# A change to a kernel

A Trainium2 kernel in raw Bass. Each change is traced through the code before it is run; then its result is given, and at the end why.

## The inputs

From the reference program:

~~~python
kernel_name = 'mk_dlrm_tower_d1_rec_r8_a4c6dd'
~~~

The reference program's inputs, by name, type and shape:

~~~text
dense_ctx: float32 [2048, 16]
ids: int32 [2048, 16]
tbl_0: float32 [1000, 16]
tbl_1: float32 [1250, 16]
tbl_2: float32 [125000, 16]
tbl_3: float32 [12500, 16]
tbl_4: float32 [1250, 16]
tbl_5: float32 [1250, 16]
tbl_6: float32 [12500, 16]
tbl_7: float32 [125000, 16]
tbl_8: float32 [12500, 16]
tbl_9: float32 [1000, 16]
tbl_10: float32 [125000, 16]
tbl_11: float32 [12500, 16]
tbl_12: float32 [12500, 16]
tbl_13: float32 [125000, 16]
tbl_14: float32 [125000, 16]
tbl_15: float32 [1000, 16]
r_x0: float32 [2048, 39, 16]
W_top1: float32 [272, 512]
b_top1: float32 [512]
W_top2: float32 [512, 256]
b_top2: float32 [256]
W_top3: float32 [256, 1]
L0_rec_w: float32 [16, 16, 16]
L0_rec_alpha: float32 [624, 16]
L0_rec_hv: float32 [16, 16, 1]
~~~

## The kernel

This version passes the check below. Parts that the changes do not touch are left out, as marked.

~~~python
import concourse.bass as bass
from concourse import mybir
from contextlib import ExitStack
F32 = mybir.dt.float32
BF16 = mybir.dt.bfloat16
I32 = mybir.dt.int32
F16 = mybir.dt.float16
ALU = mybir.AluOpType
ACT = mybir.ActivationFunctionType
AX = mybir.AxisListType
P = 128
B = 2048
NT, D = 16, 16
NE = NT * D
F, H, K = 39, 16, 16
NW = 8
N1, N2 = 512, 256
SUB = 2
W = SUB * P
STEPS = B // W
LOOPS = (STEPS - 2) // 2
NXR, NSC = 5, 2
NOH = 4
QUADS = H // 4
PB = 5 * QUADS
HALF = PB // 2
X3 = 3 * F
VOCAB = [1000, 1250, 125000, 12500, 1250, 1250, 12500, 125000, 12500, 1000, 125000, 12500, 12500, 125000, 125000, 1000]
DENSE_PAIRS = [(0, 1), (9, 15)]
DENSE = [t for pair in DENSE_PAIRS for t in pair]
NPAIR, NDENSE = len(DENSE_PAIRS), len(DENSE)
GATHERED = [t for t in range(NT) if t not in DENSE]
NG = len(GATHERED) * D
VP = 125
CHUNKS = {t: VOCAB[t] // VP for t in DENSE}
CHUNK0 = {t: sum(CHUNKS[v] for v in DENSE[:n]) for n, t in enumerate(DENSE)}
NCH = sum(CHUNKS.values())
NA = 5
WINDOW = [min((NE * f) // F, NE - NW) for f in range(F)]
def meets(tables):
    return [c for c in range(3) if any((WINDOW[f] + i) // D in tables for f in range(16 * c, min(16 * c + 16, F)) for i in range(NW))]
# ... lines 42 to 51 stand in the diff
            return ctx.enter_context(nc.sbuf_tensor(name, shape, dt))
        def sem(name):
            return ctx.enter_context(nc.semaphore(name))
# ... lines 55 to 67 stand in the diff
        idx_flat = sb("idx_flat", [P, NDENSE * B // P], I32)
        idx_flat16 = sb("idx_flat16", [P, NDENSE * B // P], F16)
        idx = sb("idx", [VP, NDENSE, B], F16)
# ... lines 71 to 89 stand in the diff
        x_parts = sb("x_parts", [P, SUB, H, X3], BF16)
        x_part = [x_parts[:, :, :, n * F:(n + 1) * F] for n in range(3)]
        x_rest = sb("x_rest", [P, SUB, H, F])
        x_t = [sb(f"x_t{u}", [X3, H, W], BF16) for u in range(2)]
        e_t = sb("e_t", [P, 2, W])
        dense_all = sb("dense_all", [D, B])
        dense_t = sb("dense_t", [D, W])
        e_rep = [sb(f"e_rep{u}", [P, 3, W]) for u in range(2)]
        prod = sb("prod", [P, PB, 2 * W])
# ... lines 99 to 118 stand in the diff
        oh_kept = sem("oh_kept")
        oh_now_ready = sem("oh_now_ready")
        dense_ready = sem("dense_ready")
# ... lines 122 to 128 stand in the diff
        sc_free = [sem(f"sc_free{k}") for k in range(NSC)]
        xr_full = [sem(f"xr_full{k}") for k in range(NXR)]
        mult = [sem(f"mult{k}") for k in range(NXR)]
        contracted = [sem(f"contracted{a}") for a in range(2)]
        z_ready = sem("z_ready")
# ... lines 134 to 145 stand in the diff
        OH_ORDER = [(t, c) for pair in DENSE_PAIRS for c in range(max(CHUNKS[t] for t in pair)) for t in pair if c < CHUNKS[t]]
        x_dram = T["r_x0"].rearrange("(s j p) f h -> p s j (f h)", p=P, j=SUB)
        ids_dram = T["ids"].rearrange("(s j p) t -> p s j t", p=P, j=SUB)
        idx_dram = nc.dram_tensor("idx16", [NDENSE, B], F16, kind="Internal").ap()
        block = ctx.enter_context(nc.Block())
        @block.sync
        def _(sp):
            def load_ids(s, u):
                sp.dma_start(ids[u][:], ids_dram[:, bass.ds(s, 1)].rearrange("p o j t -> p (o j) t")).then_inc(ids_in[u], 16)
# ... lines 155 to 181 stand in the diff
                sp.wait_ge(gathered[u], 16 * SUB * len(GATHERED) * (i + 1))
                load_ids(s + 2, u)
                sp.wait_ge(rest_done, s + 1)
                load_x(s + 2, u)
# ... lines 186 to 192 stand in the diff
                for u in range(2):
                    pool.wait_ge(ids_in[u], 16 * i + 16)
                    pool.wait_ge(e_read[u], i + ONE)
                    pool.sem_inc(turn, 1)
                    for j in range(SUB):
                        for n, t in enumerate(GATHERED):
                            nc.gpsimd.indirect_dma_start(
                                e_nat[u][:, j, n * D:(n + 1) * D], None, T[f"tbl_{t}"],
                                bass.IndirectOffsetOnAxis(ap=ids[u][:, j, t:t + 1], axis=0)).then_inc(gathered[u], 16)
        @block.scalar
        def _(act):
            def hi(i, u):
                act.wait_ge(x_loaded[u], 16 * i + 16)
                nc.scalar.activation(x_part[0], x_in[u][:].rearrange("p j (f h) -> p j h f", h=H),
                                     ACT.Copy).then_inc(hi_done, 1)
            def mid(s):
# ... lines 209 to 260 stand in the diff
                act.wait_ge(sc_full[k], before + 1)
# ... lines 262 to 269 stand in the diff
                    nc.scalar.activation(e_rep[u][:, 2, :], bank[:, 0:W], ACT.Copy).then_inc(free, 1)
                elif name[0] == "x":
                    nc.scalar.activation(x_t[u][:, 4 * m:4 * m + 4, :], bank[0:X3, :].bitcast(BF16).rearrange("p (h n) -> p h n", h=4),
                                         ACT.Copy).then_inc(free, 1)
                elif name[0] == "a":
                    nc.scalar.activation(h1[:, m, :], bank[:, 0:W], ACT.Relu, bias=b1[:, m:m + 1]).then_inc(free, 1)
                elif name[0] == "b":
                    nc.scalar.activation(h2[:, m, :], bank[:, 0:W], ACT.Relu, bias=b2[:, m:m + 1]).then_inc(free, 1)
# ... lines 278 to 304 stand in the diff
                step(i + 1, 2 * i + 1, 1, "mid")
                step(i + 1, 2 * i + 2, 0, "mid")
# ... lines 307 to 315 stand in the diff
            def rest(i, u, s):
                dve.wait_ge(hi_done, s + 1)
                dve.wait_ge(x_loaded[u], 16 * i + 16)
                nc.vector.tensor_tensor(x_rest[:], x_in[u][:].rearrange("p j (f h) -> p j h f", h=H),
                                        x_part[0], ALU.subtract).then_inc(rest_done, 1)
            def low(u, s):
                dve.wait_ge(mid_done, s + 1)
# ... lines 323 to 342 stand in the diff
            rest(0, 0, 0)
            low(0, 0)
            dve.wait_ge(small_hi, 1)
# ... lines 346 to 361 stand in the diff
                    dve.wait_ge(sc_free[k], before + 1)
                for b in range(PB):
                    k, q = b % NXR, b // NXR
                    c = (b % 5) // 2
                    dve.wait_ge(xr_full[k], PER_XR * s + q + 1)
                    if b % HALF == 0:
                        dve.wait_ge(contracted[b // HALF], s + ONE)
# ... lines 369 to 377 stand in the diff
                step(i + 1, 2 * i + 1, 1, "mid")
                step(i + 1, 2 * i + 2, 0, "mid")
            step(0, STEPS - 1, 1, "last")
        @block.tensor
        def _(pe):
            def fill(name, phase, s):
                k, before = scratch(name, phase, s)
                if not (phase == "pro" and before == 0):
                    pe.wait_ge(sc_free[k], before)
                return sc[k], sc_full[k]
            def emptied(name, phase, s):
                k, before = scratch(name, phase, s)
                pe.wait_ge(sc_free[k], before + 1)
            def transpose_x(g, phase, s):
                bank, full = fill(f"x{g}", phase, s)
                for h in range(4):
                    for j in range(SUB):
                        ins = nc.tensor.transpose(bank[0:X3, :].bitcast(BF16)[:, (h * SUB + j) * P:(h * SUB + j + 1) * P],
                                                  x_parts[:, j, 4 * g + h], ident_b)
                ins.then_inc(full, 1)
            def transpose_e(phase, s, u, count):
                pe.wait_ge(gathered[u], 16 * SUB * len(GATHERED) * count)
                bank, full = fill("eT", phase, s)
                for a in range(2):
                    for j in range(SUB):
                        ins = nc.tensor.transpose(bank[:, (a * SUB + j) * P:(a * SUB + j + 1) * P], e_nat[u][:, j, a * P:(a + 1) * P], ident)
                ins.then_inc(full, 1)
            def spread_e(phase, s):
                emptied("eT", phase, s)
                pe.wait_ge(oh_now_ready, {"pro": 1, "first": 2, "mid": s + 2}[phase])
                for name, chunks in (("e01", (0, 1)), ("e2", (2,))):
                    bank, full = fill(name, phase, s)
                    for c in chunks:
                        terms = [(sel_e[:, n, :], e_t[:, a, :]) for n, (cc, a) in enumerate(E_TERMS) if cc == c]
                        terms += [(sel_o[:, n, :], oh_now[:, a, :]) for n, (cc, a) in enumerate(OH_TERMS) if cc == c]
                        for n, (sel, e) in enumerate(terms):
                            ins = nc.tensor.matmul(bank[:, (c % 2) * W:(c % 2 + 1) * W], sel, e, start=n == 0, stop=n == len(terms) - 1)
                    ins.then_inc(full, 1)
            def spread_x(b, s, u, phase):
# ... lines 417 to 419 left out
                pe.wait_ge(mult[k], PER_XR * s + q + ONE)
# ... lines 421 to 424 left out
                else:
                    for hh in range(2):
                        ins = nc.tensor.matmul(xr[k][64 * hh:64 * hh + 64, :], sel_x[0:X3, 2, 0:64],
                                               x_t[u][0:X3, h0 + hh:h0 + 4:2, :], start=True, stop=True)
                ins.then_inc(xr_full[k], 1)
            def contract(half, s):
                for b in range(HALF * half + HALF - NXR, HALF * half + HALF):
                    pe.wait_ge(mult[b % NXR], PER_XR * s + b // NXR + 1 + ONE)
                if half == 0:
                    pe.wait_ge(z_ready, s + ONE)
                for m in range(5):
                    for q in range(4):
                        base, pp = 5 * (2 * half + q // 2), q % 2
                        pair = 4 * half + q
                        if m < 4:
                            c, a = m // 2, m % 2
                            lhs = c01[:, c, 2 * pair + a, :]
                            rhs = prod[:, base + 2 * c + pp, a * W:(a + 1) * W]
                        else:
                            lhs, rhs = c2[:, pair, :], prod[:, base + 4, pp * W:(pp + 1) * W]
                        ins = nc.tensor.matmul(zp[32 * q:32 * q + 32, half * W:(half + 1) * W], lhs, rhs,
                                               start=m == 0, stop=m == 4)
                ins.then_inc(contracted[half], 1)
            def mlp(name, phase, s, done):
                bank, full = fill(name, phase, s)
                m = int(name[1]) if name != "y" else 0
                if name[0] == "a":
                    cols = slice(m * P, (m + 1) * P)
                    pe.wait_ge(dense_ready, done + 1)
                    nc.tensor.matmul(bank[:, 0:W], w1d[:, cols], dense_t[:], start=True, stop=False)
                    pe.wait_ge(z_ready, done + 1 + ONE)
                    for a in range(2):
                        ins = nc.tensor.matmul(bank[:, 0:W], w1[:, a, cols], z[:, a, :], start=False, stop=a == 1)
                elif name[0] == "b":
                    for c in range(N1 // P):
                        emptied(f"a{c}", phase, s)
                        ins = nc.tensor.matmul(bank[:, 0:W], w2[:, c, m * P:(m + 1) * P], h1[:, c, :], start=c == 0, stop=c == N1 // P - 1)
# ... lines 462 to 485 stand in the diff
                    pair = DENSE.index(t) // 2
                    side = DENSE.index(t) % 2
                    pe.wait_ge(oh_ready[n % NOH], n // NOH + 1)
                    if pair > 0 and c == 0:
                        pe.wait_ge(oh_kept, 4 * pair)
                    for g in range(4):
# ... lines 492 to 539 stand in the diff
                step(i + 1, 2 * i + 2, 0, "mid")
# ... lines 541 to 549 stand in the diff
        c = f // 16
        for row0 in ([8 * (f - 16 * c)] if c < 2 else [8 * (f - 32), 64 + 8 * (f - 32)]):
            for i in range(NW):
                row, at = row0 + i, WINDOW[f] + i
                t, d = at // D, at % D
                for part in range(3):
                    conb[part * F + f, B_SX + c * P + row] = 1
                if t in DENSE:
                    n = OH_TERMS.index((c, DENSE.index(t) // 2))
                    for part in range(3):
                        conb[64 * (DENSE.index(t) % 2) + D * part + d, B_SO + n * P + row] = 1
                else:
                    g = GATHERED.index(t) * D + d
                    con[g % P, C_SE + E_TERMS.index((c, g // P)) * P + row] = 1
        m, f8 = f // 8, f % 8
        for i in range(NW):
# ... lines 566 to 588 stand in the diff
        T[name] = nc.dram_tensor(f"in_{name}_dram", a.shape, mybir.dt.from_np(a.dtype), kind="ExternalInput").ap()
    out = nc.dram_tensor("out_0_dram", (B, 1), F32, kind="ExternalOutput").ap()
    interaction_tower(nc, T, out)
    r = _run(nc, [arrays], core_ids=[0])
    return r.results[0]["out_0_dram"]
~~~

## The check

Each version is built for the chip and then run in the instruction-level simulator with its race detector on. The run must end, and the outputs must be finite and agree with the reference within bounds. A version can fail by a data race, a semaphore race, a deadlock, NaN or inf, wrong values, a read of memory that it has not written, or a refusal by the build. The simulator fills memory that was never written with NaN and refuses most reads of bytes that still belong to an earlier tile.

## Change 1, to the kernel above

~~~diff
--- before.py
+++ after.py
@@ -42,10 +42,14 @@
 E_TERMS = [(c, a) for c in range(3) for a in range(2) if c in meets(GATHERED[8 * a:8 * a + 8])]
 OH_TERMS = [(c, n) for c in range(3) for n in range(NPAIR) if c in meets(DENSE_PAIRS[n])]
 NET, NOT = len(E_TERMS), len(OH_TERMS)
-C_ID, C_SE, C_BD, C_ROW = 0, P, P + NET * P, P + NET * P + 32
+C_ID, C_SE, C_BD, C_ROW = 0, P, P + NET * P, P + NET * P + K
 C_END = C_ROW + NCH
-B_SX, B_SO, B_ID, B_MD = 0, 3 * P, (3 + NOT) * P, (4 + NOT) * P
-B_END = B_MD + NA * D * 64
+B_SX, B_SO, B_ID = 0, 3 * P, (3 + NOT) * P
+B_END = B_ID + P
+DG, DD = 4, 4
+V_W, V_HV, V_B1 = 0, DD * H, DD * H + DD
+V_B2, V_W3 = V_B1 + N1 // P, V_B1 + N1 // P + N2 // P
+V_END = V_W3 + N2 // P
 def interaction_tower(nc, T, out):
     with ExitStack() as ctx:
         def sb(name, shape, dt=F32):
@@ -55,13 +59,13 @@
         const = sb("const", [P, C_END])
         ident = const[:, C_ID:C_ID + P]
         sel_e = const[:, C_SE:C_SE + NET * P].rearrange("p (t r) -> p t r", t=NET)
-        bd_mask = const[:, C_BD:C_BD + 32].rearrange("p (a k) -> p a k", a=2)
+        bd_mask = const[:, C_BD:C_BD + K]
         vocab_row = const[:, C_ROW:C_ROW + NCH]
         const_b = sb("const_b", [P, B_END], BF16)
         sel_x = const_b[:, B_SX:B_SX + 3 * P].rearrange("p (c r) -> p c r", c=3)
         ident_b = const_b[:, B_ID:B_ID + P]
         sel_o = const_b[:, B_SO:B_SO + NOT * P].rearrange("p (t r) -> p t r", t=NOT)
-        sel_a = const_b[:, B_MD:].rearrange("p (m d r) -> p m d r", m=NA, d=D)
+        sel_a = sb("sel_a", [P, NA, DG, DD * 64], BF16)
         small = sb("small", [P, NA + NCH, D])
         small_rest = sb("small_rest", [P, NA + NCH, D])
         small_parts = sb("small_parts", [P, NA + NCH, 4, D], BF16)
@@ -71,19 +75,19 @@
         onehot = [sb(f"onehot{n}", [VP, B], BF16) for n in range(NOH)]
         oh_t = sb("oh_t", [P, NPAIR, B], BF16)
         oh_now = sb("oh_now", [P, NPAIR, W], BF16)
-        al = sb("al", [P, 3, 256])
-        al_t = sb("al_t", [P, 6, P])
-        w_t = sb("w_t", [P, 2, H])
-        hv_t = sb("hv_t", [P, 2])
-        w_diag = sb("w_diag", [P, 2, H * K])
+        al_t = sb("al_t", [P, 3, DD, P])
+        vectors = sb("vectors", [P, V_END])
+        w_t = vectors[:, V_W:V_W + DD * H].rearrange("p (d h) -> p d h", d=DD)
+        hv_t = vectors[:, V_HV:V_HV + DD]
+        b1 = vectors[:, V_B1:V_B1 + N1 // P]
+        b2 = vectors[:, V_B2:V_B2 + N2 // P]
+        w3 = vectors[:, V_W3:V_W3 + N2 // P]
+        w_diag = sb("w_diag", [P, DD, H * K])
         c01 = sb("c01", [P, 2, H, 32])
         c2 = sb("c2", [P, H // 2, 32])
         w1 = sb("w1", [P, 2, N1])
         w1d = sb("w1d", [D, N1])
         w2 = sb("w2", [P, N1 // P, N2])
-        w3 = sb("w3", [P, N2 // P])
-        b1 = sb("b1", [P, N1 // P])
-        b2 = sb("b2", [P, N2 // P])
         ids = [sb(f"ids{u}", [P, SUB, NT], I32) for u in range(2)]
         x_in = [sb(f"x_in{u}", [P, SUB, F * H]) for u in range(2)]
         e_nat = [sb(f"e_nat{u}", [P, SUB, NE]) for u in range(2)]
@@ -99,20 +103,25 @@
         z = sb("z", [P, 2, W])
         h1 = sb("h1", [P, N1 // P, W])
         h2 = sb("h2", [P, N2 // P, W])
-        y = sb("y", [1, B])
+        y = sb("y", [P, B // P])
+        y_t = sb("y_t", [B // P, P])
         xr = [ctx.enter_context(nc.psum_tensor(f"xr{k}", [P, 512], F32)) for k in range(NXR)]
         sc = [ctx.enter_context(nc.psum_tensor(f"sc{k}", [P, 512], F32)) for k in range(NSC)]
         zp = ctx.enter_context(nc.psum_tensor("zp", [P, 512], F32))
-        const_in, wts_in, mlp_in = sem("const_in"), sem("wts_in"), sem("mlp_in")
+        AL_BANK = (zp, xr[4], sc[0])
+        C_BANK = (zp[:, 0:256], zp[:, 256:512], xr[4][:, 0:256])
+        const_in, vectors_in, mlp_in = sem("const_in"), sem("vectors_in"), sem("mlp_in")
         ids_in = [sem(f"ids_in{u}") for u in range(2)]
         x_loaded = [sem(f"x_loaded{u}") for u in range(2)]
         gathered = [sem(f"gathered{u}") for u in range(2)]
         e_read = [sem(f"e_read{u}") for u in range(2)]
         y_out = sem("y_out")
+        yt_mm, yt_ready = sem("yt_mm"), sem("yt_ready")
         y_turn = sem("y_turn")
         turn = sem("turn")
-        small_in, idx_in, idx_cast, idx_out, idx_all = (sem(n) for n in ("small_in", "idx_in", "idx_cast", "idx_out", "idx_all"))
-        const_b_in = sem("const_b_in")
+        small_in, idx_in, idx_cast, idx_out = (sem(n) for n in ("small_in", "idx_in", "idx_cast", "idx_out"))
+        idx_all = [sem(f"idx_all{n}") for n in range(NDENSE)]
+        const_b_in, sel_a_in = sem("const_b_in"), sem("sel_a_in")
         small_hi, small_left, small_mid, small_lo = (sem(n) for n in ("small_hi", "small_left", "small_mid", "small_lo"))
         oh_ready = [sem(f"oh_ready{n}") for n in range(NOH)]
         oh_read = [sem(f"oh_read{n}") for n in range(NOH)]
@@ -122,7 +131,6 @@
         zeroed = sem("zeroed")
         diag_ready = sem("diag_ready")
         al_mm, al_ready = sem("al_mm"), sem("al_ready")
-        alt_mm, alt_ready = sem("alt_mm"), sem("alt_ready")
         c_mm, c_ready = sem("c_mm"), sem("c_ready")
         hi_done, rest_done, mid_done, lo_done = sem("hi_done"), sem("rest_done"), sem("mid_done"), sem("lo_done")
         sc_full = [sem(f"sc_full{k}") for k in range(NSC)]
@@ -134,12 +142,14 @@
         ONE = 1
         MLP_USES = ["a0", "a1", "a2", "a3", "b0", "b1", "y"]
         NEXT_USES = ["x0", "x1", "x2", "x3", "eT", "e01", "e2"]
-        ORDER = {"pro": NEXT_USES, "first": NEXT_USES, "mid": MLP_USES + NEXT_USES, "last": MLP_USES, "end": MLP_USES}
-        PER_STEP = len(ORDER["mid"])
-        assert PER_STEP % NSC == 0 and PB % NXR == 0
+        MIXED = ["a0", "a1", "a2", "a3", "x0", "x1", "b0", "x2", "x3", "b1", "eT", "y", "e01", "e2"]
+        ORDER = {"pro": NEXT_USES, "first": MIXED, "mid": MIXED, "last": MLP_USES, "end": MLP_USES}
+        PER_STEP = len(MIXED)
+        assert PER_STEP % NSC == 0 and PB % NXR == 0 and sorted(MIXED) == sorted(MLP_USES + NEXT_USES)
         PER_XR = PB // NXR
-        AT = {"pro": 0, "first": len(NEXT_USES), "mid": 0, "last": PER_STEP * (STEPS - 1), "end": PER_STEP * (STEPS - 1) + len(MLP_USES)}
-        assert PER_STEP == 2 * len(NEXT_USES)
+        USES0 = len(NEXT_USES)
+        AT = {"pro": 0, "first": USES0, "mid": USES0, "last": USES0 + PER_STEP * (STEPS - 1),
+              "end": USES0 + PER_STEP * (STEPS - 1) + len(MLP_USES)}
         def scratch(name, phase, s):
             n = AT[phase] + ORDER[phase].index(name)
             return n % NSC, n // NSC + (PER_STEP // NSC * s if phase == "mid" else 0)
@@ -155,27 +165,17 @@
             def load_x(s, u):
                 sp.dma_start(x_in[u][:], x_dram[:, bass.ds(s, 1)].rearrange("p o j c -> p (o j) c")).then_inc(x_loaded[u], 16)
             load_ids(0, 0)
-            for n, t in enumerate(DENSE):
-                sp.dma_start(idx_flat[n * 32:n * 32 + 32, :], T["ids_t"][t].rearrange("(a n) -> a n", a=32)).then_inc(idx_in, 16)
+            sp.dma_start(idx_flat[:], T["small_ids"].rearrange("t (a n) -> (t a) n", a=P // NDENSE)).then_inc(idx_in, 16)
             load_x(0, 0)
-            sp.wait_ge(zeroed, 1)
-            sp.dma_start(small[:, 0:NA - 1, :], T["L0_rec_alpha"][0:(NA - 1) * P].rearrange("(m p) k -> p m k", p=P)).then_inc(small_in, 16)
-            sp.dma_start(small[0:F * 16 - (NA - 1) * P, NA - 1, :], T["L0_rec_alpha"][(NA - 1) * P:]).then_inc(small_in, 16)
-            for t in DENSE:
-                sp.dma_start(small[0:VP, NA + CHUNK0[t]:NA + CHUNK0[t] + CHUNKS[t], :],
-                             T[f"tbl_{t}"].rearrange("(p c) d -> p c d", p=VP)).then_inc(small_in, 16)
-            sp.dma_start(const[:], T["const"]).then_inc(const_in, 16)
+            sp.dma_start(small[:], T["alpha_and_tables"]).then_inc(small_in, 16)
             sp.wait_ge(idx_out, 16)
-            sp.dma_start(idx[:].rearrange("p t n -> p (t n)"),
-                         idx_dram.rearrange("(o t) n -> o (t n)", o=1).to_broadcast([VP, NDENSE * B])).then_inc(idx_all, 16)
-            sp.dma_start(const_b[:], T["const_b"]).then_inc(const_b_in, 16)
+            for n in range(NDENSE):
+                sp.dma_start(idx[:, n, :], idx_dram[n:n + 1, :].to_broadcast([VP, B])).then_inc(idx_all[n], 16)
             load_ids(1, 1)
             load_x(1, 1)
-            w1_dram = T["W_top1"][0:NE].rearrange("(k a h) n -> h k a n", a=2, h=8)
-            for hh in range(8):
-                sp.dma_start(w1[16 * hh:16 * hh + 16], w1_dram[hh]).then_inc(mlp_in, 16)
+            sp.dma_start(w1[:], T["W_top1_z"]).then_inc(mlp_in, 16)
+            sp.dma_start(w2[:], T["W_top2"].rearrange("(c p) n -> p c n", p=P)).then_inc(mlp_in, 16)
             sp.dma_start(w1d[:], T["W_top1"][NE:NE + D]).then_inc(mlp_in, 16)
-            sp.dma_start(w2[:], T["W_top2"].rearrange("(c p) n -> p c n", p=P)).then_inc(mlp_in, 16)
             sp.dma_start(dense_all[:], T["dense_ctx_t"]).then_inc(mlp_in, 16)
             def ahead(i, u):
                 s = 2 * i + u
@@ -186,7 +186,7 @@
             with sp.Fori(0, STEPS // 2 - 1) as i:
                 ahead(i, 0)
                 ahead(i, 1)
-        WTS, MLP, SMALL = 16 * 17, 16 * 14, 16 * (2 + NDENSE)
+        MLP = 16 * 4
         @block.gpsimd
         def _(pool):
             with pool.Fori(0, STEPS // 2) as i:
@@ -209,52 +209,47 @@
                 act.wait_ge(rest_done, s + 1)
                 nc.scalar.activation(x_part[1], x_rest[:], ACT.Copy).then_inc(mid_done, 1)
             act.sem_inc(z_ready, ONE)
+            act.dma_start(const[:], T["const"]).then_inc(const_in, 16)
             act.wait_ge(idx_cast, 1)
-            act.dma_start(idx_dram.rearrange("t (a n) -> (t a) n", a=32), idx_flat16[:]).then_inc(idx_out, 16)
-            with nc.allow_non_contiguous_dma(reason="w, hv and biases go to partitions element by element, once"):
-                for a in range(2):
-                    for kk in range(8):
-                        act.dma_start(w_t[16 * kk:16 * kk + 16, a, :],
-                                      T["L0_rec_w"][8 * a + kk].rearrange("h d -> d h")).then_inc(wts_in, 16)
-                act.dma_start(hv_t[:], T["L0_rec_hv"].rearrange("(a k) d o -> (k d) (a o)", a=2)).then_inc(wts_in, 16)
-                act.dma_start(b1[:], T["b_top1"].rearrange("(m p) -> p m", p=P)).then_inc(mlp_in, 16)
-                act.dma_start(b2[:], T["b_top2"].rearrange("(m p) -> p m", p=P)).then_inc(mlp_in, 16)
-                act.dma_start(w3[:], T["W_top3"].rearrange("(m p) o -> p (m o)", p=P)).then_inc(mlp_in, 16)
+            act.dma_start(idx_dram.rearrange("t (a n) -> (t a) n", a=P // NDENSE), idx_flat16[:]).then_inc(idx_out, 16)
+            act.dma_start(const_b[:], T["const_b"]).then_inc(const_b_in, 16)
+            act.dma_start(vectors[:], T["vectors"]).then_inc(vectors_in, 16)
+            act.dma_start(sel_a[:].rearrange("p m g r -> p (m g r)"), T["sel_a"]).then_inc(sel_a_in, 16)
             hi(0, 0)
-            act.wait_ge(small_in, SMALL)
-            act.wait_ge(zeroed, 4)
+            act.wait_ge(small_in, 16)
             nc.scalar.activation(small_parts[:, :, 0, :], small[:], ACT.Copy).then_inc(small_hi, 1)
             mid(0)
             act.wait_ge(small_left, 1)
             nc.scalar.activation(small_parts[:, :, 1, :], small_rest[:], ACT.Copy).then_inc(small_mid, 1)
-            act.wait_ge(al_mm, 1)
-            nc.scalar.activation(al[:, 0:2, :], zp[:].rearrange("p (c q) -> p c q", c=2), ACT.Copy).then_inc(al_ready, 1)
-            act.wait_ge(al_mm, 2)
-            nc.scalar.activation(al[:, 2, :], xr[4][:, 0:256], ACT.Copy).then_inc(al_ready, 1)
-            for n in range(2):
-                act.wait_ge(alt_mm, n + 1)
-                t0, t1 = (0, 4) if n == 0 else (4, 6)
-                nc.scalar.activation(al_t[:, t0:t1, :], sc[n][:, 0:(t1 - t0) * P].rearrange("p (t r) -> p t r", t=t1 - t0),
-                                     ACT.Copy).then_inc(alt_ready, 1)
-            act.wait_ge(c_mm, 3)
-            for c in range(3):
-                c_ps = (zp[:, 0:256], zp[:, 256:512], xr[4][:, 0:256])[c].rearrange("p (q a k) -> p q a k", a=2, k=K)
-                for a in range(2):
-                    if c < 2:
-                        dst = c01[:, c].rearrange("p (q a) k -> p q a k", a=2)[:, :, a, 16 * a:16 * a + 16]
-                        src = c_ps[:, :, a, :]
-                    else:
-                        dst = c2[64 * a:64 * a + 64, :, 16 * a:16 * a + 16]
-                        src = c_ps[64 * a:64 * a + 64, :, a, :]
-                    nc.scalar.activation(dst, src, ACT.Copy).then_inc(c_ready, 1)
-            for n in range(NPAIR):
+            def setup_c():
+                for c in range(2):
+                    act.wait_ge(al_mm, c + 1)
+                    nc.scalar.activation(al_t[:, c], AL_BANK[c][:].rearrange("p (d r) -> p d r", d=DD), ACT.Copy).then_inc(al_ready, 1)
+                act.wait_ge(al_mm, 3)
+                al2 = AL_BANK[2][:, 0:DD * 64].rearrange("p (d r) -> p d r", d=DD)
+                for half in range(2):
+                    nc.scalar.activation(al_t[:, 2, :, 64 * half:64 * half + 64], al2, ACT.Copy).then_inc(al_ready, 1)
+                act.wait_ge(c_mm, 3)
+                act.wait_ge(zeroed, 5)
+                for c in range(3):
+                    c_ps = C_BANK[c].rearrange("p (q a k) -> p q a k", a=2, k=K)
+                    for a in range(2):
+                        if c < 2:
+                            dst = c01[:, c].rearrange("p (q a) k -> p q a k", a=2)[:, :, a, 16 * a:16 * a + 16]
+                            src = c_ps[:, :, a, :]
+                        else:
+                            dst = c2[64 * a:64 * a + 64, :, 16 * a:16 * a + 16]
+                            src = c_ps[64 * a:64 * a + 64, :, a, :]
+                        nc.scalar.activation(dst, src, ACT.Copy).then_inc(c_ready, 1)
+            def keep(n, banks):
                 last = max(k for k in range(NCH) if OH_ORDER[k][0] in DENSE_PAIRS[n])
                 act.wait_ge(oh_read[last % NOH], last // NOH + 1)
-                for g in range(4):
+                for g in banks:
                     nc.scalar.activation(oh_t[:, n, g * 512:(g + 1) * 512], xr[g][:], ACT.Copy).then_inc(oh_kept, 1)
-            act.wait_ge(mlp_in, MLP)
             def dense_slice(s):
                 nc.scalar.activation(dense_t[:], dense_all[:, bass.ts(s, W)], ACT.Copy).then_inc(dense_ready, 1)
+            def oh_slice(s):
+                nc.scalar.activation(oh_now[:], oh_t[:, :, bass.ts(s, W)], ACT.Copy).then_inc(oh_now_ready, 1)
             def empty(name, phase, s, u):
                 k, before = scratch(name, phase, s)
                 bank, free, m = sc[k], sc_free[k], int(name[1]) if name[0] in "abx" else 0
@@ -262,8 +257,8 @@
                 if name == "eT":
                     act.sem_inc(e_read[u], 1)
                     nc.scalar.activation(e_t[:], bank[:].rearrange("p (a n) -> p a n", a=2), ACT.Copy).then_inc(free, 1)
-                    after = {"pro": 0, "first": 1, "mid": s + 1}[phase]
-                    nc.scalar.activation(oh_now[:], oh_t[:, :, bass.ts(after, W)], ACT.Copy).then_inc(oh_now_ready, 1)
+                    if phase != "pro":
+                        oh_slice(1 if phase == "first" else s + 1)
                 elif name == "e01":
                     nc.scalar.activation(e_rep[u][:, 0:2, :], bank[:].rearrange("p (a n) -> p a n", a=2), ACT.Copy).then_inc(free, 1)
                 elif name == "e2":
@@ -278,27 +273,33 @@
                 else:
                     act.sem_inc(y_turn, 1)
                     done = {"mid": s - 1, "last": STEPS - 2, "end": STEPS - 1}[phase]
-                    nc.scalar.activation(y[:, bass.ts(done, W)], bank[0:1, 0:W], ACT.Copy).then_inc(free, 1)
+                    nc.scalar.activation(y[:, bass.ts(done, SUB)], bank[:, 0:SUB], ACT.Copy).then_inc(free, 1)
             def step(i, s, u, phase):
                 if phase != "last":
                     hi(i, 1 - u)
                 for name in ORDER[phase]:
-                    if name == "a2" or name == "x0" and phase == "first":
-                        if phase != "last":
-                            mid(s + 1)
+                    if name == "x0":
+                        mid(s + 1)
                     if name == "e01":
-                        act.wait_ge(contracted[1], s + 1 + ONE)
-                        nc.scalar.activation(z[:], zp[:].rearrange("p (a n) -> p a n", a=2), ACT.Copy).then_inc(z_ready, 1)
                         act.wait_ge(mult[(PB - 1) % NXR], PER_XR * s + ONE)
-                    empty(name, phase, s, 1 - u)
+                    if phase == "first" and name in MLP_USES:
+                        k, before = scratch(name, phase, s)
+                        act.wait_ge(sc_full[k], before + 1)
+                        act.sem_inc(sc_free[k], 1)
+                    else:
+                        empty(name, phase, s, 1 - u)
                     if name == "a3":
                         dense_slice(s)
-                if phase == "first":
-                    dense_slice(s)
-                if phase == "last":
-                    act.wait_ge(contracted[1], s + 1 + ONE)
-                    nc.scalar.activation(z[:], zp[:].rearrange("p (a n) -> p a n", a=2), ACT.Copy).then_inc(z_ready, 1)
-            for name in ORDER["pro"]:
+                act.wait_ge(contracted[1], s + 1 + ONE)
+                nc.scalar.activation(z[:], zp[:].rearrange("p (a n) -> p a n", a=2), ACT.Copy).then_inc(z_ready, 1)
+            for name in NEXT_USES[:4]:
+                empty(name, "pro", 0, 0)
+            keep(0, range(4))
+            setup_c()
+            keep(1, range(2))
+            oh_slice(0)
+            act.wait_ge(mlp_in, MLP)
+            for name in NEXT_USES[4:]:
                 empty(name, "pro", 0, 0)
             step(0, 0, 0, "first")
             with act.Fori(0, LOOPS) as i:
@@ -307,9 +308,10 @@
             step(0, STEPS - 1, 1, "last")
             for name in ORDER["end"]:
                 empty(name, "end", 0, 0)
-            k, before = scratch("y", "end", 0)
-            act.wait_ge(sc_free[k], before + 1)
-            act.dma_start(out.rearrange("n o -> o n"), y[:]).then_inc(y_out, 16)
+            act.wait_ge(yt_mm, 1)
+            nc.scalar.activation(y_t[:], zp[0:B // P, 0:P], ACT.Copy).then_inc(yt_ready, 1)
+            act.wait_ge(yt_ready, 1)
+            act.dma_start(out.rearrange("(c p) o -> c (p o)", p=P), y_t[:]).then_inc(y_out, 16)
             act.wait_ge(y_out, 16)
         @block.vector
         def _(dve):
@@ -323,20 +325,18 @@
                 nc.vector.tensor_tensor(x_part[2], x_rest[:], x_part[1],
                                         ALU.subtract).then_inc(lo_done, 1)
             def diagonal():
-                dve.wait_ge(wts_in, WTS)
-                dve.wait_ge(const_in, 16)
-                for a in range(2):
+                dve.wait_ge(vectors_in, 16)
+                for dd in range(DD):
                     nc.vector.scalar_tensor_tensor(
-                        out=w_diag[:, a].rearrange("p (h k) -> p h k", k=K),
-                        in0=w_t[:, a].rearrange("p (h o) -> p h o", o=1).to_broadcast([P, H, K]), scalar=hv_t[:, a:a + 1],
-                        in1=bd_mask[:, a:a + 1, :].to_broadcast([P, H, K]), op0=ALU.mult, op1=ALU.mult).then_inc(diag_ready, 1)
+                        out=w_diag[:, dd].rearrange("p (h k) -> p h k", k=K),
+                        in0=w_t[:, dd].rearrange("p (h o) -> p h o", o=1).to_broadcast([P, H, K]), scalar=hv_t[:, dd:dd + 1],
+                        in1=bd_mask.rearrange("p (o k) -> p o k", o=1).to_broadcast([P, H, K]), op0=ALU.mult, op1=ALU.mult).then_inc(diag_ready, 1)
             for k in range(NXR):
                 dve.sem_inc(mult[k], ONE)
-            nc.vector.memset(small[:], 0.0).then_inc(zeroed, 1)
             nc.vector.memset(c01[:], 0.0).then_inc(zeroed, 1)
             nc.vector.memset(c2[:], 0.0).then_inc(zeroed, 1)
             nc.vector.memset(small_parts[:, :, 3, :], 0.0).then_inc(zeroed, 1)
-            dve.wait_ge(idx_in, 16 * NDENSE)
+            dve.wait_ge(idx_in, 16)
             nc.vector.tensor_copy(idx_flat16[:], idx_flat[:]).then_inc(idx_cast, 1)
             for u in range(2):
                 nc.vector.memset(e_nat[u][:, :, NG:], 0.0).then_inc(zeroed, 1)
@@ -346,16 +346,20 @@
             nc.vector.tensor_tensor(small_rest[:], small[:], small_parts[:, :, 0, :], ALU.subtract).then_inc(small_left, 1)
             dve.wait_ge(small_mid, 1)
             nc.vector.tensor_tensor(small_parts[:, :, 2, :], small_rest[:], small_parts[:, :, 1, :], ALU.subtract).then_inc(small_lo, 1)
-            dve.wait_ge(idx_all, 16)
             dve.wait_ge(const_in, 16)
             for n, (t, c) in enumerate(OH_ORDER):
+                if c == 0:
+                    dve.wait_ge(idx_all[DENSE.index(t)], 16)
                 if n >= NOH:
                     dve.wait_ge(oh_read[n % NOH], n // NOH)
                 row = CHUNK0[t] + c
                 nc.vector.tensor_scalar(onehot[n % NOH][:], idx[:, DENSE.index(t), :], vocab_row[0:VP, row:row + 1], None,
                                         ALU.is_equal).then_inc(oh_ready[n % NOH], 1)
-                if n == 3:
+                if n == 9:
                     diagonal()
+            dve.wait_ge(oh_read[(NCH - 1) % NOH], (NCH - 1) // NOH + 1)
+            for g in range(2, 4):
+                nc.vector.tensor_copy(oh_t[:, NPAIR - 1, g * 512:(g + 1) * 512], xr[g][:]).then_inc(oh_kept, 1)
             def step(i, s, u, phase):
                 for name in ("e01", "e2"):
                     k, before = scratch(name, "pro", 0) if phase == "first" else scratch(name, "mid", s - 1)
@@ -369,9 +373,9 @@
                     nc.vector.tensor_tensor(prod[:, b, :].rearrange("p (a n) -> p a n", a=2),
                                             xr[k][:].rearrange("p (a n) -> p a n", a=2),
                                             e_rep[u][:, c:c + 1, :].to_broadcast([P, 2, W]), ALU.mult).then_inc(mult[k], 1)
-                    if b == 1 and phase != "last":
+                    if b == 9 and phase != "last":
                         rest(i, 1 - u, s + 1)
-                    if b == 6 and phase != "last":
+                    if b == 14 and phase != "last":
                         low(1 - u, s + 1)
             step(0, 0, 0, "first")
             with dve.Fori(0, LOOPS) as i:
@@ -462,24 +466,32 @@
                 else:
                     for c in range(N2 // P):
                         emptied(f"b{c}", phase, s)
-                        ins = nc.tensor.matmul(bank[0:1, 0:W], w3[:, c:c + 1], h2[:, c, :], start=c == 0, stop=c == N2 // P - 1)
+                    for j in range(SUB):
+                        for c in range(N2 // P):
+                            ins = nc.tensor.matmul(bank[:, j:j + 1], h2[:, c, j * P:(j + 1) * P], w3[:, c:c + 1], start=c == 0, stop=c == N2 // P - 1)
                 ins.then_inc(full, 1)
             for a in range(2):
                 pe.sem_inc(e_read[a], ONE)
                 pe.sem_inc(contracted[a], ONE)
-            pe.wait_ge(const_b_in, 16)
-            pe.wait_ge(small_lo, 1)
-            for c in range(3):
-                al_ps = (zp[:, 0:256], zp[:, 256:512], xr[4][:, 0:256])[c].rearrange("p (k d) -> p k d", k=K)
-                for d in range(D):
-                    for part in range(3):
-                        for tile in range(2):
-                            m = 2 * c + tile if c < 2 else NA - 1
-                            rows = min(P, F * 16 - m * P)
-                            ins = nc.tensor.matmul(al_ps[64 * tile:64 * tile + 64, :, d], sel_a[0:rows, m, d, :],
-                                                   small_parts[0:rows, m, part, :], start=part == 0, stop=part == 2)
-                if c > 0:
-                    ins.then_inc(al_mm, 1)
+            def setup_c():
+                pe.wait_ge(sel_a_in, 16)
+                for m in range(NA):
+                    c, half = m // 2, m % 2
+                    rows = min(P, F * 16 - m * P)
+                    for g in range(DG):
+                        dst = AL_BANK[c][32 * g:32 * g + 32, 0:DD * (P if c < 2 else 64)].rearrange("p (d r) -> p d r", d=DD)
+                        for part in range(3):
+                            ins = nc.tensor.matmul(dst[:, :, 64 * half:64 * half + 64],
+                                                   small_parts[0:rows, m, part:part + 2, :].rearrange("p a k -> p (a k)"),
+                                                   sel_a[0:rows, m, g].rearrange("p (d r) -> p d r", d=DD), start=part == 0, stop=part == 2)
+                    if half == 1 or m == NA - 1:
+                        ins.then_inc(al_mm, 1)
+                pe.wait_ge(al_ready, 4)
+                pe.wait_ge(diag_ready, DD)
+                for c in range(3):
+                    for dd in range(DD):
+                        ins = nc.tensor.matmul(C_BANK[c], al_t[:, c, dd, :], w_diag[:, dd, :], start=dd == 0, stop=dd == DD - 1)
+                    ins.then_inc(c_mm, 1)
             def lookup(n0, n1):
                 for n in range(n0, n1):
                     t, c = OH_ORDER[n]
@@ -492,48 +504,46 @@
                         ins = nc.tensor.matmul(xr[g][64 * side:64 * side + 64, :], small_parts[0:VP, NA + CHUNK0[t] + c].rearrange("p a d -> p (a d)"),
                                                onehot[n % NOH][:, g * 512:(g + 1) * 512], start=c == 0, stop=c == CHUNKS[t] - 1)
                     ins.then_inc(oh_read[n % NOH], 1)
-            lookup(0, 4)
-            pe.wait_ge(const_in, 16)
-            for t in range(6):
-                pe.wait_ge(al_ready, 1 if t < 4 else 2)
-                ins = nc.tensor.transpose(sc[t // 4][:, (t % 4) * P:(t % 4 + 1) * P], al[:, t // 2, (t % 2) * P:(t % 2 + 1) * P], ident)
-                if t % 4 == 3 or t == 5:
-                    ins.then_inc(alt_mm, 1)
-            pe.wait_ge(diag_ready, 2)
-            for c in range(3):
-                pe.wait_ge(alt_ready, 1 if c < 2 else 2)
-                for a in range(2):
-                    ins = nc.tensor.matmul((zp[:, 0:256], zp[:, 256:512], xr[4][:, 0:256])[c], al_t[:, 2 * c + a, :], w_diag[:, a, :],
-                                           start=a == 0, stop=a == 1)
-                ins.then_inc(c_mm, 1)
-            lookup(4, NCH)
-            pe.wait_ge(c_ready, 6)
-            pe.wait_ge(mlp_in, MLP)
-            pe.wait_ge(zeroed, 6)
+            pe.wait_ge(const_b_in, 16)
+            pe.wait_ge(zeroed, 5)
             pe.wait_ge(lo_done, 1)
             for g in range(QUADS):
                 transpose_x(g, "pro", 0)
+            pe.wait_ge(small_lo, 1)
+            PAIR1 = sum(CHUNKS[t] for t in DENSE_PAIRS[0])
+            lookup(0, PAIR1)
+            emptied("x2", "pro", 0)
+            setup_c()
+            lookup(PAIR1, NCH)
+            pe.wait_ge(const_in, 16)
             transpose_e("pro", 0, 0, 1)
             spread_e("pro", 0)
+            pe.wait_ge(oh_kept, 4 * NPAIR)
+            pe.wait_ge(c_ready, 6)
+            pe.wait_ge(mlp_in, MLP)
             def step(i, s, u, phase):
-                after = {4: ["a0"], 6: ["a1"], 8: ["a2"], 10: ["a3"], 12: ["C0", "b0"], 13: ["b1"], 15: ["y"],
-                         16: ["x0"], 17: ["x1"], 18: ["x2"], 19: ["x3"]}
+                after = {4: ["a0"], 5: ["a1"], 6: ["a2"], 7: ["a3"], 14: ["C0"], 15: ["x0"], 16: ["x1", "b0"], 17: ["x2"],
+                         18: ["x3"], 19: ["b1", "eT", "y", "e", "C1"]}
                 for b in range(PB):
                     spread_x(b, s, u, phase)
                     for piece in after.get(b, []):
-                        if piece == "C0":
-                            contract(0, s)
+                        if piece[0] == "C":
+                            contract(int(piece[1]), s)
+                        elif piece in MLP_USES:
+                            if phase == "first":
+                                _, full = fill(piece, phase, s)
+                                pe.sem_inc(full, 1)
+                            else:
+                                mlp(piece, phase, s, s - 1)
+                        elif phase == "last":
+                            continue
                         elif piece[0] == "x":
-                            if phase != "last":
-                                pe.wait_ge(lo_done, s + 2)
-                                transpose_x(int(piece[1]), phase, s)
-                        elif phase != "first":
-                            mlp(piece, phase, s, s - 1)
-                if phase != "last":
-                    transpose_e(phase, s, 1 - u, i + 1)
-                contract(1, s)
-                if phase != "last":
-                    spread_e(phase, s)
+                            pe.wait_ge(lo_done, s + 2)
+                            transpose_x(int(piece[1]), phase, s)
+                        elif piece == "eT":
+                            transpose_e(phase, s, 1 - u, i + 1)
+                        else:
+                            spread_e(phase, s)
             step(0, 0, 0, "first")
             with pe.Fori(0, LOOPS) as i:
                 step(i + 1, 2 * i + 1, 1, "mid")
@@ -541,9 +551,12 @@
             step(0, STEPS - 1, 1, "last")
             for name in ORDER["end"]:
                 mlp(name, "end", 0, STEPS - 1)
+            emptied("y", "end", 0)
+            nc.tensor.transpose(zp[0:B // P, 0:P], y[:], ident).then_inc(yt_mm, 1)
 def shape_constants():
     import numpy as np
     con, conb = np.zeros((P, C_END), np.float32), np.zeros((P, B_END), np.float32)
+    sel = np.zeros((P, NA, DG, DD, 64), np.float32)
     con[:, C_ID:C_ID + P] = np.eye(P)
     conb[:, B_ID:B_ID + P] = np.eye(P)
     for f in range(F):
@@ -566,23 +579,43 @@
             for j in range(16):
                 for d in range(D):
                     if (256 * f + 16 * j + d) // F == WINDOW[f] + i:
-                        conb[16 * f8 + j, B_MD + (m * D + d) * 64 + 8 * f8 + i] = 1
-    for p in range(P):
-        for a in range(2):
-            con[p, C_BD + 16 * a + 8 * a + p // 16] = 1
+                        sel[16 * f8 + j, m, d // DD, d % DD, 8 * f8 + i] = 1
+    for g in range(DG):
+        for k in range(K):
+            con[32 * g + k, C_BD + k] = 1
     for t in DENSE:
         for c in range(CHUNKS[t]):
             con[:VP, C_ROW + CHUNK0[t] + c] = np.arange(VP) * CHUNKS[t] + c
-    return con, conb.astype(mybir.dt.np(BF16))
+    return con, conb.astype(mybir.dt.np(BF16)), sel.reshape(P, -1).astype(mybir.dt.np(BF16))
+def laid_out(inputs):
+    import numpy as np
+    a = {name: np.asarray(v) for name, v in inputs.items()}
+    small = np.zeros((P, NA + NCH, D), np.float32)
+    alpha = a["L0_rec_alpha"]
+    for m in range(NA):
+        rows = alpha[m * P:(m + 1) * P]
+        small[:len(rows), m] = rows
+    for t in DENSE:
+        small[:VP, NA + CHUNK0[t]:NA + CHUNK0[t] + CHUNKS[t]] = a[f"tbl_{t}"].reshape(VP, CHUNKS[t], D)
+    vectors = np.zeros((P, V_END), np.float32)
+    for g in range(DG):
+        cols = slice(DD * g, DD * g + DD)
+        vectors[32 * g:32 * g + K, V_W:V_W + DD * H] = a["L0_rec_w"][:, :, cols].transpose(0, 2, 1).reshape(K, DD * H)
+        vectors[32 * g:32 * g + K, V_HV:V_HV + DD] = a["L0_rec_hv"][:, cols, 0]
+    for at, name in ((V_B1, "b_top1"), (V_B2, "b_top2"), (V_W3, "W_top3")):
+        cols = a[name].reshape(-1, P).T
+        vectors[:, at:at + cols.shape[1]] = cols
+    w1 = a["W_top1"][0:NE].reshape(K, 2, H // 2, N1).transpose(2, 0, 1, 3).reshape(P, 2, N1)
+    return {"alpha_and_tables": small, "vectors": vectors, "W_top1_z": w1, "dense_ctx_t": a["dense_ctx"].T,
+            "small_ids": a["ids"][:, DENSE].T}
 def kernel(**inputs):
     import numpy as _np
     import concourse.bacc as _bacc
     from concourse.bass_utils import run_bass_kernel_spmd as _run
     nc = _bacc.Bacc("TRN2", target_bir_lowering=False, num_devices=1)
     arrays, T = {}, {}
-    const, const_b = shape_constants()
-    inputs = {**inputs, "const": const, "const_b": const_b, "dense_ctx_t": _np.asarray(inputs["dense_ctx"]).T,
-              "ids_t": _np.asarray(inputs["ids"]).T}
+    const, const_b, sel_a = shape_constants()
+    inputs = {**inputs, **laid_out(inputs), "const": const, "const_b": const_b, "sel_a": sel_a}
     for name in inputs:
         a = _np.ascontiguousarray(inputs[name])
         arrays[f"in_{name}_dram"] = a
~~~

### Trace

1. The hunks, in order.
 - Constants: `C_ROW` shrinks, `sel_a` leaves `const_b`, and `DG`, `DD` and the `V_*` columns appear.
 - Buffers: `sel_a`, `al_t`, `vectors` (with w_t, hv_t, b1, b2, w3 as views), `w_diag`, `y`, `y_t`; `al` goes.
 - Semaphores: `vectors_in`, `sel_a_in`, `yt_mm`, `yt_ready` and a list `idx_all`; `alt_*` goes.
 - `ORDER`/`AT` use `MIXED`; the DMAs on SP and ACT are regrouped.
 - ACT gets `setup_c`, `keep`, `oh_slice` and dummy uses in "first"; DVE gets a new `diagonal` and copies two `oh_t` pieces.
 - PE gets a new `setup_c`, prologue order, `after` table, y matmuls and a last transpose.
 - The host lays out the arrays.

2. DMA counts. `mlp_in` receives w1, w2, w1d and dense_all: 4 × 16 = 64 = `MLP`. `idx_in`, `small_in`, `const_in`, `vectors_in` and `sel_a_in` each receive one DMA and are waited at 16. Each `idx_all[n]` has one DMA, waited at c == 0 of its table. `small_ids` is [4, 2048], viewed as [128, 16*4 = 64], the shape of `idx_flat`. All match.

3. Does removing the memset of `small` leave bytes unwritten? `small[:]` is loaded whole from a zero-padded array. `zeroed` now gets c01, c2, part 3 and two e_nat = 5; both waits ask 5. Part 3 is read by PE only after that wait.

4. Who orders b1, b2, w3 after their DMA, with no `vectors_in` wait on ACT or PE? DVE waits it in `diagonal`, PE waits `diag_ready, DD`, and ACT waits `c_mm, 3`, which follows. The chain closes before any MLP use.

5. Alpha matmuls. NA = 5, so m = 0..4 gives c = 0,0,1,1,2 and `al_mm` 1, 2, 3. Output is 32 partitions at 32g, N = 4*64 = 256. The weights are parts (0,1), (1,2), (2,3): rows 0..15 of each quadrant hold the full three-part sum, rows 16..31 a finite leftover, multiplied by zero rows of w, hv and mask.
 Does the second half's start spoil the first half in one bank? The Trainium skill's PSUM page says the start flag clears bits over bank × quadrants, not data; the first group has already stopped. It closes.
 Row: 64*half + 8*f8 + i equals 8*(f%16) + i. For c = 2, ACT copies 64 columns twice, covering `al_t` in full.

6. Reuse of banks: `C_BANK` writes zp and xr[4] after `al_ready` 4 = 1+1+2, so ACT has read them. sc[0]: x0 and x2 use it, and `emptied("x2", "pro", 0)` waits sc_free[0] >= 2. eT, the next use of sc[0], comes after the `al_ready` wait. Does a bank collide? Each pair is ordered.
 The product sums d over four quadrants and four dd; `vectors` holds w and hv at 32g + k for d = 4g + dd, so the sum covers all 16.

7. Prologue cycle? The chunk counts are 8, 10, 8, 8, so NCH = 34 and PAIR1 = 18. DVE does rest and low, then the parts, then one-hots; at n = 9 it needs oh_read[1] >= 2, from n = 5. PE starts `lookup(0, 18)` after lo_done and small_lo, neither needing one-hots. ACT empties x0..x3, then waits oh_read[1] >= 5 (n = 17), which PE reaches without ACT. PE's `setup_c` waits on ACT's, which follows `keep(0)`. `lookup(18, 34)` waits oh_kept 4. ACT then does `keep(1)` and `oh_slice(0)`, and `spread_e` has its oh_now_ready 1. No cycle.

8. Does DVE's copy of xr[2], xr[3] meet another access? ACT takes xr[0], xr[1]: other banks. DVE waits the last `oh_read`; PE waits oh_kept 8 = 4+2+2 before `step`. DVE's increments need the second lookup, itself behind value 4, so they cannot satisfy that earlier wait. ACT reads DVE's columns 1024.. only for slices 4 and up, after sc_full increments that follow PE's oh_kept wait. `oh_slice(0)` reads columns 0..255, written by ACT itself in `keep`; ACT's queue is strict FIFO by the Trainium skill's PSUM page, with `keep(1)`'s g = 1 copy between the nearest write and this read.

9. Scratch numbering: 7 prologue uses; first is 7 + index; mid at s is 7 + 14s + index; last starts 7 + 98 = 105; end 112. DVE's `scratch(name, "mid", s - 1)` at s = 1 gives 7 + index, the first step's. PE order from `after`: a0 a1 a2 a3 x0 x1 b0 x2 x3 b1 eT y e01 e2, equal to MIXED.
 In "first", PE waits sc_free, then raises full by one; ACT waits full and raises free. Could these sequencer increments overtake earlier engine increments? Each side has already waited on the other's previous turn, so no.

10. Steady state at s = 3. PE a0 needs dense_ready >= 3 (slices 0..2) and z_ready >= 4 (initial 1 plus three steps). At b = 14, C0 waits products 5..9. x0 at b = 15 waits lo_done 5; DVE does rest after 9 and low after 14, needing mid(4), which ACT reaches after a3, emptied from PE b = 7. DVE needs xr for 14 only, already filled. C1 then waits products 15..19; z copies at step end after contracted[1] >= 5. The next C0 waits z_ready, guarding zp. Step 7 skips x and e pieces in both engines.

11. Is x_t's wait in `spread_x` consistent? Its lines are left out; an unchanged use of `scratch` sees the consistent numbering above.

12. Output. y column is 2*done + j, row p, so batch (2s + j)*128 + p, as `(c p)` writes it. The two column groups in one bank run one after the other. The last transpose waits `emptied("y", "end")`; zp was last read before z_ready, which "end" a0 awaited. y_t is read by DMA after yt_ready. `ident` was awaited by const_in.

13. Host layouts: w1 as (h, k, a, n) puts row 16h + k as before; tables as (p, c, d) match `(p c) d`. SBUF shrinks: y loses about 8 KB, al 3 KB, against gains of 3 KB and 2 KB.

14. Forecast: nothing found fails. The riskiest new access is the reuse of zp, xr[4] and sc[0] in `setup_c`, closed by `pe.wait_ge(al_ready, 4)` and `emptied("x2", "pro", 0)`. A residual doubt is the omitted lines of `spread_x`. The version is expected to pass.

Verdict before the run: it passes the check (chance of passing: 84 in 100).

### Result

The version failed with a data race.

~~~text
RaceCondition: Single-core race (core 0)
READ(oh_t) without proper synchronization with prior op WRITE(oh_t) which is Activation instruction #28, but this READ is only synchronized with Activation instructions through #21.
Prior Instruction I-321 : ACT Activation wait:S[oh_read1]>=9 out=[dt.bfloat16@oh_t_set+2048:[[4096, 128], [1, 512]]] in=[dt.float32@xr0_set:[[512, 128], [1, 512]], 0, 1, 0] func=ActivationFunctionType.Copy  update:S[oh_kept]++1
Current Instruction I-323 : ACT Activation out=[dt.bfloat16@oh_now_set:[[512, 128], [1, 512]]] in=[dt.bfloat16@oh_t_set:[[4096, 128], [2048, 2], [1, 256]], 0, 1, 0] func=ActivationFunctionType.Copy  update:S[oh_now_ready]++1
~~~

## Trying a fix

The prior write I-321 fills `oh_t` from element 2048 for 512 elements: pair 1, g = 0, in `keep(1, range(2))`. The read I-323 is `oh_slice(0)`, whose two runs of 256 include columns 0..255 of that pair. Only the g = 1 copy stands between them, and ACT waits on no semaphore there; the reader is ordered only after ACT #21, while the write is #28. Queue order does not prove a write has landed. The change moved `oh_slice(0)` out of the eT turn to directly behind `keep`. A repair needs a wait covering `keep(1)`. A count of 6 could be 4 from `keep(0)` plus DVE's 2, so only the full 8 = 4 * NPAIR proves it. Placed before `oh_slice(0)`, it also orders DVE's two pieces ahead of later slices.

~~~diff
--- before.py
+++ after.py
@@ -298,4 +298,5 @@
             setup_c()
             keep(1, range(2))
+            act.wait_ge(oh_kept, 4 * NPAIR)
             oh_slice(0)
             act.wait_ge(mlp_in, MLP)
~~~

The count 8 needs all four copies of pair 0, ACT's two and DVE's two of pair 1, so every write of `oh_t` precedes the read. The new risk is a cycle: DVE's copies need `oh_read[1]` at 9, from the second lookup, whose ACT inputs all come before this wait, so none closes. Later ACT reads follow the same wait. A second hidden fault, perhaps around left-out lines of `spread_x`, is the remaining doubt. Chance of passing: 88 in 100.

The patched version passed the check.

The pass bears out that the missing completion wait was the fault; the patched version was not run on a chip. The patch cures it. It also holds `oh_slice(0)` behind DVE's two `oh_t` pieces, which that slice does not read, so it gives up that overlap. A separate semaphore for ACT's two pair 1 copies, waited at 2, would ask for less; no run tested that.

## Why change 1 failed

The checker's rule, shown by its message, is that a read on the same engine needs a proven completion of the write.

The earlier kernel ran both `keep` loops before emptying `x0` to `x3`. Its slice came after a round trip, from `sc_free` to PE's fill to `sc_full`, which proved those copies complete.

Chip harm is unclear: the Trainium skill's VectorE page measures stale same-engine reads, but for DVE one intervening operation removed them. This ACT pair, with one copy between, was not run on a chip.

The trace in hindsight. Step 8 went wrong. It visited the very read, `oh_slice(0)`, and closed it with "ACT's queue is strict FIFO" and the g = 1 copy standing between. Strict FIFO is a statement about the queue; it was taken as completion of the earlier write and its visibility to the next reader. The measured help of an intervening operation is for DVE, and this checker did not count the g = 1 copy as a proof.

The printed code showed the gap: the same diff writes `act.wait_ge(yt_ready, 1)` after ACT's own copy into `y_t`, and nothing like it before `oh_slice(0)`. Step 8's count of 8 = 4+2+2 for `oh_kept` is right, but only PE waited on it; the patched version makes ACT wait on it too.

To carry over. When a change moves a read of a buffer next to the same engine's write of it, look for a wait that proves that write complete, direct or by a round trip through another engine. FIFO order on ACT did not satisfy this checker.
